# A change to a kernel

A Trainium2 kernel in Tile for eight cores. Each change is traced through the code before it is run; then its result is given, and at the end why.

## The inputs

From the reference program:

~~~python
kernel_name = 'mk_seq_preln_d1_jaxref_r4_71c0b6'
~~~

The reference program's inputs, by name, type and shape, before any split over the cores:

~~~text
L0_attn_X: bfloat16 [8, 512, 256]
L0_attn_Wq: bfloat16 [256, 1024]
L0_attn_Wk: bfloat16 [256, 256]
L0_attn_Wv: bfloat16 [256, 256]
L0_attn_Wo: bfloat16 [1024, 256]
L0_ffn_ln1_g: bfloat16 [256]
L0_ffn_ln1_b: bfloat16 [256]
L0_ffn_w1: bfloat16 [1024, 256]
L0_ffn_b1: bfloat16 [1024]
L0_ffn_ln2_g: bfloat16 [1024]
L0_ffn_ln2_b: bfloat16 [1024]
L0_ffn_w2: bfloat16 [256, 1024]
L0_ffn_b2: bfloat16 [256]
~~~

## The kernel

This version passes the check below.

~~~python
from contextlib import ExitStack
import ml_dtypes
import numpy as np
import concourse.bass as bass
from concourse import mybir
from concourse.libnrt import PhysicalAddress, get_dma_mask_from_physical, logical_to_physical_core_id
BF = mybir.dt.bfloat16
F32 = mybir.dt.float32
ALU = mybir.AluOpType
ACT = mybir.ActivationFunctionType
AX = mybir.AxisListType
ET = mybir.EngineType
NT = 7
QW = 55
KW = 122
EPS = 1e-5
BIG = 1e30
def input_shard_spec():
    return {"L0_attn_X": (("core_a", "core_b", "hbm"), None, None)}
def bcast(ap, dims):
    return bass.AP(tensor=ap.tensor, offset=ap.offset, ap=[ap.ap[0]] + dims)
def kernel(tc, ins, outs):
    nc = tc.nc
    x = ins["L0_attn_X"]
    out = outs[0]
    q = np.arange(64)[:, None]
    k = np.arange(128)[None, :]
    ok0 = k <= q
    ok1 = (k <= q + 64) & ((k < 4) | (k >= q + 1))
    j = k - 4
    ok2 = (j < 0) | ((q <= j) & (j <= q + 63))
    ml = np.stack([np.where(o, 0.0, -BIG) for o in (ok0, ok1, ok2)], 1)
    ml = np.concatenate([ml, ml], 0).astype(ml_dtypes.bfloat16)
    qq = np.arange(512)[:, None]
    kk_ = np.arange(512)[None, :]
    mf = np.where((kk_ <= qq) & ((kk_ < 4) | (kk_ >= qq - 63)), 0.0, -3e38).astype(ml_dtypes.bfloat16)
    ident_d = nc.inline_tensor(np.eye(128).astype(ml_dtypes.bfloat16), name="ident_c")
    ml_d = nc.inline_tensor(ml.reshape(128, 384), name="maskl_c")
    mf_d = nc.inline_tensor(mf, name="maskf_c")
    with (
        tc.sbuf_pool(name="const", bufs=1) as cp,
        tc.sbuf_pool(name="work", bufs=2) as wp,
        tc.psum_pool(name="psum", bufs=1) as pp,
        ExitStack() as es,
    ):
        xt = cp.tile([128, 4, 256], BF, name="xt")
        xv = x[0].rearrange("(i p) d -> p i d", p=128)
        nc.sync.dma_start(out=xt[:, 0:2, :], in_=xv[:, 0:2, :])
        nc.scalar.dma_start(out=xt[:, 2:4, :], in_=xv[:, 2:4, :])
        ident = cp.tile([128, 128], BF, name="ident")
        nc.scalar.dma_start(out=ident[:], in_=ident_d[:, :])
        wk = cp.tile([128, 2, 256], BF, name="wk")
        wv = cp.tile([128, 2, 256], BF, name="wv")
        wq = cp.tile([128, 2, 1024], BF, name="wq")
        nc.scalar.dma_start(out=wk[:], in_=ins["L0_attn_Wk"].rearrange("(k p) n -> p k n", p=128))
        wqv = ins["L0_attn_Wq"].rearrange("(k p) (cc half c d) -> k cc half p c d", p=128, cc=2, half=2, c=4)
        wqd = wq[:].rearrange("p k (cc c half d) -> k cc half p c d", cc=2, half=2, c=4)
        for cc in range(2):
            for half in range(2):
                for kk in range(2):
                    nc.sync.dma_start(out=wqd[kk, cc, half], in_=wqv[kk, cc, half])
        nc.scalar.dma_start(out=wv[:], in_=ins["L0_attn_Wv"].rearrange("(k p) n -> p k n", p=128))
        maskl = cp.tile([128, 3, 128], BF, name="maskl")
        nc.sync.dma_start(out=maskl[:].rearrange("p a b -> p (a b)"), in_=ml_d[:, :])
        pid = nc.gpsimd.partition_id()
        own = cp.tile([128, 512], BF, name="own")
        og = cp.tile([128, 2], BF, name="og")
        nc.gpsimd.dma_start(out=own[:, 0:256], in_=ins["L0_ffn_w1"][bass.ds(pid * 128, 128), :])
        vecs = cp.tile([32, 128], BF, name="vecs")
        nc.vector.memset(vecs[:], 0.0)
        for name, r0, n in (
            ("ln1_g", 0, 2),
            ("ln1_b", 2, 2),
            ("b1", 4, 8),
            ("ln2_g", 12, 8),
            ("ln2_b", 20, 8),
            ("b2", 28, 2),
        ):
            nc.sync.dma_start(
                out=vecs[r0 : r0 + n, :],
                in_=ins["L0_ffn_" + name].rearrange("(n p) -> n p", p=128),
            )
        wo = cp.tile([128, 8, 256], BF, name="wo")
        wov = ins["L0_attn_Wo"].rearrange("(cc half c d) n -> cc half d c n", cc=2, half=2, c=4, d=64)
        for cc in range(2):
            for half in range(2):
                nc.sync.dma_start(
                    out=wo[half * 64 : half * 64 + 64, cc * 4 : cc * 4 + 4, :], in_=wov[cc, half]
                )
        maskf = cp.tile([128, 4, 512], BF, name="maskf")
        nc.sync.dma_start(out=maskf[:], in_=mf_d.rearrange("(i p) n -> p i n", p=128))
        ones = cp.tile([128, 128], BF, name="ones")
        nc.vector.memset(ones[:], 1.0)
        ones32 = cp.tile([128, 128], F32, name="ones32")
        nc.vector.memset(ones32[:], 1.0)
        mhalf = cp.tile([128, 2], F32, name="mhalf")
        nc.vector.memset(mhalf[:], -0.5)
        xT = cp.tile([128, 2, 520], BF, name="xT")
        qT = cp.tile([128, 8, 520], BF, name="qT")
        kp = cp.tile([128, 2, 520], BF, name="kp")
        vn = cp.tile([128, 4, 4, 65], BF, name="vn")
        v = cp.tile([128, 8, 4, 65], BF, name="v")
        rall = cp.tile([128, 9, 2, 4], F32, name="rall")
        w2g = cp.tile([128, 8, 256], BF, name="w2g")
        for t in (xT[:, :, 512:520], qT[:, :, 512:520], kp[:, :, 512:520]):
            nc.vector.memset(t, 0.0)
        for t in (vn[:, :, :, 64:65], rall[:]):
            nc.vector.memset(t, 1.0)
        def warm(n):
            wt = pp.tile([128, 512], F32, name="warm", tag="s", bufs=2)
            for i in range(n):
                nc.tensor.matmul(
                    wt[:], lhsT=ones[:], rhs=bcast(ones[:, 0:1], [[0, 4], [1, 128]]), start=True, stop=True
                )
        wall = cp.tile([128, 8, 772], BF, name="wall")
        mineW = cp.tile([128, 772], BF, name="mineW")
        aall = cp.tile([128, 8, 2], F32, name="aall")
        every = [cp.tile([128, 8, 256], BF, name="every%d" % i) for i in range(4)]
        mine = [cp.tile([128, 256], BF, name="mine%d" % i) for i in range(4)]
        cl = es.enter_context(
            tc.collective(
                replica_groups=[list(range(8))],
                shared_outs=[aall[:], wall[:]] + [e[:] for e in every],
                sems=6,
            )
        )
        st4 = cp.tile([128, 4, 6], F32, name="st4")
        mv4 = cp.tile([128, 4, 2], F32, name="mv4")
        rs4 = cp.tile([128, 4], F32, name="rs4")
        xn = cp.tile([128, 4, 256], BF, name="xn")
        def norm1_stats():
            for h in range(2):
                for i in (2 * h, 2 * h + 1):
                    nc.vector.bn_stats(out=st4[:, i, :], in_=xt[:, i, :])
                for i in (2 * h, 2 * h + 1):
                    nc.vector.bn_aggr(out=mv4[:, i, :], in_=st4[:, i, :])
                rs = rs4[:, 2 * h : 2 * h + 2]
                nc.vector.tensor_scalar(
                    out=rs, in0=mv4[:, 2 * h : 2 * h + 2, 1], scalar1=EPS, scalar2=None, op0=ALU.add
                )
                nc.gpsimd.tensor_tensor(out=rs, in0=rs, in1=mhalf[:], op=ALU.pow)
                if h == 1:
                    nc.gpsimd.dma_start(
                        out=own[:, 256:512].rearrange("p (c h) -> p c h", c=2),
                        in_=ins["L0_ffn_w2"].rearrange("(c p) h -> p c h", p=128)[:, :, bass.ds(pid * 128, 128)],
                    )
        def norm1(h):
            pT = pp.tile([128, 2, 256], BF, name="pT", tag="s", bufs=2)
            for e in range(2):
                i = 2 * h + e
                nc.vector.tensor_scalar(
                    out=xn[:, i, :],
                    in0=xt[:, i, :],
                    scalar1=mv4[:, i, 0:1],
                    scalar2=rs4[:, i : i + 1],
                    op0=ALU.subtract,
                    op1=ALU.mult,
                )
                for c in range(2):
                    nc.tensor.transpose(
                        pT[:, c, e * 128 : e * 128 + 128], xn[:, i, c * 128 : c * 128 + 128], ident[:]
                    )
            dst = xT[:, :, h * 256 : h * 256 + 256]
            if h == 0:
                nc.vector.tensor_copy(out=dst, in_=pT[:])
            else:
                nc.scalar.copy(out=dst, in_=pT[:])
        def queries(h, c):
            pq = pp.tile([128, 2, 256], F32, name="pq", tag="o" if h == 0 and c < 4 else "y", bufs=2)
            for e in range(2):
                for kk in range(2):
                    nc.tensor.matmul(
                        pq[:, e, :],
                        lhsT=wq[:, kk, (c + e) * 128 : (c + e) * 128 + 128],
                        rhs=xT[:, kk, h * 256 : h * 256 + 256],
                        start=kk == 0,
                        stop=kk == 1,
                    )
            dst = qT[:, c : c + 2, h * 256 : h * 256 + 256]
            if h == 1 or c % 4 == 0:
                nc.scalar.copy(out=dst, in_=pq[:])
            else:
                nc.vector.tensor_copy(out=dst, in_=pq[:])
        kA = cp.tile([128, 2, NT, KW], BF, name="kA")
        def keys():
            for cc in range(2):
                pk = pp.tile([128, 512], F32, name="pk", tag="s", bufs=2)
                for kk in range(2):
                    nc.tensor.matmul(
                        pk[:],
                        lhsT=wk[:, kk, cc * 128 : cc * 128 + 128],
                        rhs=xT[:, kk, 0:512],
                        start=kk == 0,
                        stop=kk == 1,
                    )
                if cc == 0:
                    nc.scalar.copy(out=kp[:, cc, 0:512], in_=pk[:])
                else:
                    nc.vector.tensor_copy(out=kp[:, cc, 0:512], in_=pk[:])
            for cc in range(2):
                nc.vector.tensor_copy(out=kA[:, cc, :, 0:4], in_=bcast(kp[:, cc, 0:4], [[0, NT], [1, 4]]))
                nc.vector.tensor_copy(
                    out=kA[:, cc, :, 4:KW], in_=bcast(kp[:, cc, 65:66], [[QW, NT], [1, 118]])
                )
        def vals(t2):
            pv = pp.tile([128, 2, 4, 64], F32, name="pv", tag="o", bufs=2)
            for e in range(2):
                t = t2 * 2 + e
                for kk in range(2):
                    nc.tensor.matmul(
                        pv[:, e, :, :],
                        lhsT=xT[:, kk, t * 128 : t * 128 + 128],
                        rhs=wv[:, kk, :],
                        start=kk == 0,
                        stop=kk == 1,
                    )
            dst = vn[:, t2 * 2 : t2 * 2 + 2, :, 0:64]
            if t2 == 0:
                nc.scalar.copy(out=dst, in_=pv[:])
            else:
                nc.vector.tensor_copy(out=dst, in_=pv[:])
        def windows():
            nc.sync.dma_start(
                out=v[0:4, 1:8].rearrange("p t a b -> p t (a b)"), in_=bcast(vn[0:4, 0], [[0, 7], [1, 260]])
            )
            for t in range(1, 8):
                a = 65 + QW * (t - 1)
                b = min(a + 118, 512)
                m = (a // 128 + 1) * 128
                for lo, hi in ((a, m), (m, b)):
                    if lo < hi:
                        r = 4 + lo - a
                        nc.sync.dma_start(
                            out=v[r : r + hi - lo, t].rearrange("p a b -> p (a b)"),
                            in_=vn[lo % 128 : lo % 128 + hi - lo, lo // 128].rearrange("p a b -> p (a b)"),
                        )
        yT = cp.tile([128, 8, 520], BF, name="yT")
        units = [(0, 0, 64, 0, 64), (0, 1, 128, 64, 64)] + [
            (t, 2, KW - t // 7, 73 + QW * t, QW) for t in range(1, 8)
        ]
        def scores(ui):
            t, mi, nk, q0, nq = units[ui]
            ps = pp.tile([128, 2, 512], F32, name="ps_s", tag="s", bufs=2)
            for half in range(2):
                hs = slice(half * 64, half * 64 + nq)
                nc.tensor.matmul(
                    ps[0:nk, half, 0 : 8 * nq],
                    lhsT=maskl[hs, mi, 0:nk],
                    rhs=bcast(ident[hs, half * 64 : half * 64 + 1], [[0, 8], [1, nq]]),
                    start=True,
                    stop=False,
                )
            for cc in range(2):
                for half in range(2):
                    hs = slice(half * 64, half * 64 + 64)
                    nc.tensor.matmul(
                        ps[0:nk, half, cc * 4 * nq : (cc + 1) * 4 * nq],
                        lhsT=kp[hs, cc, 0:nk] if t == 0 else kA[hs, cc, t - 1, 0:nk],
                        rhs=qT[hs, cc * 4 : cc * 4 + 4, q0 : q0 + nq],
                        start=False,
                        stop=cc == 1,
                    )
            p = wp.tile([128, 2, 512], BF, name="p", bufs=3)
            nc.scalar.activation(
                out=p[0:nk, :, 0 : 8 * nq], in_=ps[0:nk, :, 0 : 8 * nq], func=ACT.Exp, scale=0.125
            )
            return p
        yns = {}
        def values(ui, pm):
            t, mi, nk, q0, nq = units[ui]
            yn = wp.tile([128, 2, 2, 2, 64], BF, name="yn", bufs=4)
            yns[ui] = yn
            pos = []
            if ui >= 7:
                both = pp.tile([128, 2, 512], F32, name="po_s", tag="s", bufs=2)
            for cc in range(2):
                if ui >= 7:
                    po = both[:, cc, 0:260].rearrange("p (a b d) -> p a b d", a=2, b=2)
                else:
                    po = pp.tile([128, 2, 2, 65], F32, name="po", tag="o", bufs=2)
                pos.append(po)
                for half in range(2):
                    for hp in range(2):
                        o = cc * 4 * nq + hp * 2 * nq
                        nc.tensor.matmul(
                            po[0 : 2 * nq, hp, half, :],
                            lhsT=pm[0:nk, half, o : o + 2 * nq],
                            rhs=(v[0:nk, t] if t else vn[0:nk, 0])[:, cc * 2 + half, :],
                            start=True,
                            stop=True,
                        )
            for cc in range(2):
                nc.vector.reciprocal(
                    out=rall[0 : 2 * nq, ui, cc, :].rearrange("p (a b) -> p a b", a=2),
                    in_=pos[cc][0 : 2 * nq, :, :, 64],
                )
            for cc in range(2):
                nc.vector.tensor_tensor(
                    out=yn[0 : 2 * nq, cc].rearrange("p a b d -> p (a b) d"),
                    in0=pos[cc][0 : 2 * nq].rearrange("p a b d -> p (a b) d")[:, :, 0:64],
                    in1=bcast(rall[0 : 2 * nq, ui, cc, :], [[1, 4], [0, 64]]),
                    op=ALU.mult,
                )
        def turn(ui):
            t, mi, nk, q0, nq = units[ui]
            yn = yns[ui]
            py = pp.tile([128, 8 * 64], BF, name="py", tag="y", bufs=2)
            for cc in range(2):
                for hp in range(2):
                    o = (cc * 4 + hp * 2) * nq
                    nc.tensor.transpose(
                        py[:, o : o + 2 * nq],
                        yn[0 : 2 * nq, cc, hp].rearrange("p b d -> p (b d)"),
                        ident[0 : 2 * nq, 0 : 2 * nq],
                    )
            dst = yT[:, :, q0 : q0 + nq]
            pv = py[:, 0 : 8 * nq].rearrange("p (c q) -> p c q", q=nq)
            if ui == 8:
                nc.vector.tensor_copy(out=dst, in_=pv)
            else:
                nc.scalar.copy(out=dst, in_=pv)
        av = cp.tile([128, 2], F32, name="av")
        vc = cp.tile([128, 32], F32, name="vc")
        vcb = cp.tile([128, 32], BF, name="vcb")
        def ternary_sums():
            asum = cp.tile([128, 2], F32, name="asum")
            junk = cp.tile([128, 512], BF, name="junk")
            for i in range(2):
                fs = slice(i * 256, i * 256 + 256)
                nc.vector.scalar_tensor_tensor(
                    out=junk[:, fs],
                    in0=own[:, fs],
                    scalar=-1.0,
                    in1=own[:, fs],
                    op0=ALU.mult,
                    op1=ALU.max,
                    accum_out=asum[:, i : i + 1],
                )
            cl.remote_dma_broadcast_einops(
                aall[:], asum[:], remote_sem=cl.sems[4], repeat="R p f -> S p R f"
            )
            cl.wait_inc(cl.sems[4], 16, acquire=[aall[:]])
        def ternary_weights():
            pa = pp.tile([128, 8, 2], F32, name="pa", tag="y", bufs=2)
            nc.tensor.matmul(
                pa[:].rearrange("p r w -> p (r w)"),
                lhsT=ones32[:],
                rhs=aall[:].rearrange("p r w -> p (r w)"),
                start=True,
                stop=True,
            )
            thr = cp.tile([128, 4], F32, name="thr")
            nc.vector.tensor_reduce(
                out=av[:], in_=pa[:].rearrange("p r w -> p w r"), axis=AX.X, op=ALU.add
            )
            nc.vector.tensor_scalar(
                out=av[:], in0=av[:], scalar1=1.0 / 262144, scalar2=1e-5, op0=ALU.mult, op1=ALU.max
            )
            nc.vector.tensor_scalar(out=thr[:, 0:2], in0=av[:], scalar1=0.5, scalar2=None, op0=ALU.mult)
            nc.vector.tensor_scalar(out=thr[:, 2:4], in0=av[:], scalar1=-0.5, scalar2=None, op0=ALU.mult)
            lo = cp.tile([128, 512], BF, name="lo")
            hi = cp.tile([128, 512], BF, name="hi")
            hls.extend([lo, hi, thr])
        def ternary_split(i):
            lo, hi, thr = hls
            fs = slice(i * 256, i * 256 + 256)
            nc.gpsimd.tensor_scalar(
                out=lo[:, fs], in0=own[:, fs], scalar1=thr[:, 2 + i : 3 + i], scalar2=None, op0=ALU.is_lt
            )
        def ternary_join(i):
            lo, hi, thr = hls
            fs = slice(i * 256, i * 256 + 256)
            nc.vector.scalar_tensor_tensor(
                out=hi[:, fs], in0=own[:, fs], scalar=thr[:, i : i + 1], in1=lo[:, fs], op0=ALU.is_gt, op1=ALU.subtract
            )
        hls = []
        def ternary_turn():
            hi = hls[1]
            pw = pp.tile([128, 512], BF, name="pw", tag="y", bufs=2)
            for c in range(4):
                nc.tensor.transpose(pw[:, c * 128 : c * 128 + 128], hi[:, c * 128 : c * 128 + 128], ident[:])
            nc.scalar.copy(out=mineW[:, 0:512], in_=pw[:])
            ogf = cp.tile([128, 2], F32, name="ogf")
            nc.vector.tensor_scalar(out=ogf[:], in0=og[:], scalar1=av[:, 1:2], scalar2=None, op0=ALU.mult)
            nc.vector.tensor_copy(out=og2[:], in_=ogf[:])
            nc.vector.tensor_scalar(
                out=mineW[:, 512:768], in0=mineW[:, 256:512], scalar1=ogf[:, 0:1], scalar2=None, op0=ALU.mult
            )
        og2 = cp.tile([128, 2], BF, name="og2")
        def ternary_send():
            pcol = pp.tile([128, 2, 2], F32, name="pcol", tag="y", bufs=2)
            for c in range(2):
                nc.tensor.matmul(
                    pcol[:, c, :],
                    lhsT=mineW[:, 256 + c * 128 : 384 + c * 128],
                    rhs=og2[:],
                    start=True,
                    stop=True,
                )
            nc.vector.tensor_copy(out=mineW[:, 768:772], in_=pcol[:].rearrange("p c k -> p (c k)"))
            cl.remote_dma_broadcast_einops(
                wall[:], mineW[:], remote_sem=cl.sems[5], repeat="R p f -> S p R f"
            )
            cl.wait_inc(cl.sems[5], 16, acquire=[wall[:]])
        bfull = cp.tile([128, 256], F32, name="bfull")
        gs = cp.tile([128, 256], F32, name="gs")
        def vectors():
            pvec = pp.tile([128, 32], BF, name="pvec", tag="y", bufs=2)
            nc.tensor.transpose(pvec[:], vecs[:], ident[0:32, 0:32])
            nc.vector.tensor_copy(out=vc[:], in_=pvec[:])
            nc.vector.tensor_copy(out=vcb[:], in_=vc[:])
        cs = cp.tile([128, 4], BF, name="cs")
        def row_sums():
            csf = cp.tile([128, 4], F32, name="csf")
            nc.vector.tensor_reduce(
                out=csf[:], in_=wall[:, :, 768:772].rearrange("p r k -> p k r"), axis=AX.X, op=ALU.add
            )
            cb = csf[:].rearrange("p (c k) -> p c k", k=2)[:, :, 1]
            nc.vector.tensor_tensor(out=cb, in0=cb, in1=vc[:, 28:30], op=ALU.add)
            nc.vector.tensor_copy(out=cs[:], in_=csf[:])
        def rows():
            pgb = pp.tile([128, 2, 256], F32, name="pgb", tag="y", bufs=2)
            for w in range(2):
                for c in range(2):
                    cols = slice(c * 128, c * 128 + 128)
                    nc.tensor.matmul(
                        pgb[:, w, cols],
                        lhsT=bcast(cs[:, c * 2 + w : c * 2 + w + 1], [[0, 128]]),
                        rhs=ident[:],
                        start=True,
                        stop=True,
                    )
            nc.scalar.activation(out=gs[:], in_=pgb[:, 0, :], func=ACT.Copy, scale=1.0 / 1024)
            nc.scalar.copy(out=bfull[:], in_=pgb[:, 1, :])
        def center(eng, jjs):
            for jj in jjs:
                eng.tensor_tensor(
                    out=w2g[:, jj, :], in0=wall[:, jj, 512:768], in1=gs[:], op=ALU.subtract
                )
        yT4 = yT[:, :, 0:512].rearrange("p c (i q) -> p c i q", q=128)
        x2 = cp.tile([128, 4, 256], F32, name="x2")
        zz = cp.tile([128, 4, 256], BF, name="zz")
        hT = cp.tile([128, 2, 512], BF, name="hT")
        uT = cp.tile([128, 8, 4, 129], BF, name="uT")
        nc.vector.memset(uT[:, :, :, 128:129], 1.0)
        pos = {}
        mvs = {}
        def project(i, cs=range(8), into=None):
            if into is not None:
                pos[0] = into
            elif 0 in cs:
                pos[0] = pp.tile([128, 256], F32, name="pw_o", tag="y", bufs=2)
            if 0 in cs:
                nc.tensor.matmul(pos[0][:], lhsT=ident[:], rhs=xt[:, i, :], start=True, stop=False)
            for c in cs:
                nc.tensor.matmul(pos[0][:], lhsT=yT4[:, c, i, :], rhs=wo[:, c, :], start=False, stop=c == 7)
        def stats(i):
            po = pos[0]
            st = wp.tile([128, 6], F32, name="st", bufs=4)
            mv = wp.tile([128, 2], F32, name="mv", bufs=4)
            rs = wp.tile([128, 1], F32, name="rs", bufs=4)
            nc.vector.bn_stats(out=st[:], in_=po[:])
            nc.vector.bn_aggr(out=mv[:], in_=st[:])
            nc.vector.tensor_scalar(
                out=rs[:], in0=mv[:, 1:2], scalar1=1.0 + EPS, scalar2=EPS * EPS, op0=ALU.mult, op1=ALU.add
            )
            nc.gpsimd.tensor_tensor(out=rs[:], in0=rs[:], in1=mhalf[:, 0:1], op=ALU.pow)
            mvs[0] = (mv, rs)
        def keep(i, eng):
            if eng is nc.scalar:
                eng.copy(out=x2[:, i, :], in_=pos[0][:])
            else:
                eng.tensor_copy(out=x2[:, i, :], in_=pos[0][:])
        def standard(i, src, mvr=None):
            mv, rs = mvs[0] if mvr is None else mvr
            nc.vector.tensor_scalar(
                out=zz[:, i, :], in0=src, scalar1=mv[:, 0:1], scalar2=rs[:], op0=ALU.subtract, op1=ALU.mult
            )
        def addb(i):
            nc.gpsimd.tensor_tensor(out=x2[:, i, :], in0=x2[:, i, :], in1=bfull[:], op=ALU.add)
        def turn_hidden(tiles):
            n = len(tiles) * 128
            ts = slice(tiles[0] * 128, tiles[0] * 128 + n)
            for c in range(2):
                pz = pp.tile([128, 256], BF, name="pz", tag="o", bufs=2)
                for e, i in enumerate(tiles):
                    nc.tensor.transpose(
                        pz[:, e * 128 : e * 128 + 128], zz[:, i, c * 128 : c * 128 + 128], ident[:]
                    )
                if c == 0 or tiles[0] == 0:
                    nc.vector.tensor_scalar(
                        out=hT[:, c, ts],
                        in0=pz[:],
                        scalar1=vc[:, c : c + 1],
                        scalar2=vc[:, 2 + c : 3 + c],
                        op0=ALU.mult,
                        op1=ALU.add,
                    )
                else:
                    nc.scalar.activation(
                        out=hT[:, c, ts],
                        in_=pz[:],
                        func=ACT.Identity,
                        scale=vc[:, c : c + 1],
                        bias=vc[:, 2 + c : 3 + c],
                    )
        def gelu_table():
            nc.scalar.activation(out=junk1[:], in_=ones32[0:1, 0:1], func=ACT.Gelu)
        junk1 = cp.tile([1, 1], F32, name="junk1")
        def hidden(tiles, jjs=range(8)):
            n = len(tiles) * 128
            ts = slice(tiles[0] * 128, tiles[0] * 128 + n)
            for jj in jjs:
                pu = pp.tile([128, 256], F32, name="pu", tag="so"[jj % 2] if tiles[0] == 0 else "o", bufs=2)
                for c in range(2):
                    nc.tensor.matmul(
                        pu[:, 0:n],
                        lhsT=wall[:, jj, c * 128 : c * 128 + 128],
                        rhs=hT[:, c, ts],
                        start=c == 0,
                        stop=c == 1,
                    )
                nc.scalar.activation(
                    out=uT[:, jj, tiles[0] : tiles[0] + len(tiles), 0:128],
                    in_=pu[:, 0:n].rearrange("p (e q) -> p e q", q=128),
                    func=ACT.Gelu,
                    scale=av[:, 0:1],
                    bias=vc[:, 4 + jj : 5 + jj],
                )
        def guard():
            ok = cp.tile([128, 72], F32, name="ok")
            cnt = cp.tile([128, 1], F32, name="cnt")
            rf = rall[:].rearrange("p a b c -> p (a b c)")
            nc.vector.tensor_scalar(out=ok[:], in0=rf, scalar1=1e-30, scalar2=None, op0=ALU.is_gt)
            nc.vector.scalar_tensor_tensor(
                out=ok[:], in0=rf, scalar=1e30, in1=ok[:], op0=ALU.is_lt, op1=ALU.mult, accum_out=cnt[:]
            )
            return cnt
        def verdict(cnt):
            bad = cp.tile([1, 1], mybir.dt.int32, name="bad")
            pc = pp.tile([1, 1], F32, name="pc", tag="s", bufs=2)
            nc.tensor.matmul(pc[:], lhsT=cnt[:], rhs=ones32[:, 0:1], start=True, stop=True)
            nc.vector.tensor_scalar(
                out=bad[:], in0=pc[:], scalar1=128 * 72 - 0.5, scalar2=None, op0=ALU.is_lt
            )
            return bad
        def redo(bad, po2):
            flag = nc.values_load(
                bad[0:1, 0:1], engines=[ET.PE, ET.DVE, ET.Activation, ET.Pool, ET.SP], min_val=0, max_val=1
            )
            with tc.If(flag > 0):
                vp = cp.tile([128, 4, 2, 128], BF, name="vp")
                for t in range(4):
                    pv = pp.tile([128, 256], F32, name="pvf", tag="o", bufs=2)
                    for kk in range(2):
                        nc.tensor.matmul(
                            pv[:],
                            lhsT=xT[:, kk, t * 128 : t * 128 + 128],
                            rhs=wv[:, kk, :],
                            start=kk == 0,
                            stop=kk == 1,
                        )
                    nc.vector.tensor_copy(out=vp[:, t].rearrange("p a b -> p (a b)"), in_=pv[:])
                kf = cp.tile([128, 512], BF, name="kf")
                vf = cp.tile([128, 4, 128], BF, name="vf")
                with tc.For_i(0, 2) as cc:
                    nc.vector.tensor_copy(out=kf[:], in_=kp[:, bass.ds(cc, 1), 0:512])
                    nc.vector.tensor_copy(out=vf[:], in_=vp[:, :, bass.ds(cc, 1), :])
                    with tc.For_i(0, 4) as c4:
                        with tc.For_i(0, 4) as i:
                            exact(kf, vf, cc * 4 + c4, i)
                with tc.For_i(0, 2) as i:
                    ii = bass.ds(i, 1)
                    project(ii)
                    stats(ii)
                    keep(ii, nc.vector)
                    standard(ii, x2[:, ii, :])
                project(2, into=po2)
                turn_hidden([0, 1])
                hidden([0, 1], range(4))
        def exact(kf, vf, c, i):
            qf = wp.tile([128, 128], BF, name="qf", bufs=2)
            qv = qT[:, :, 0:512].rearrange("p c (i q) -> p c i q", q=128)
            nc.vector.tensor_copy(out=qf[:], in_=qv[:, bass.ds(c, 1), bass.ds(i, 1), :])
            for half in range(2):
                hs = slice(half * 64, half * 64 + 64)
                ps = pp.tile([128, 512], F32, name="psf", tag="o", bufs=2)
                nc.tensor.matmul(ps[:], lhsT=qf[hs, :], rhs=kf[hs, :], start=True, stop=True)
                sm = wp.tile([128, 512], F32, name="smf", bufs=2)
                mx = wp.tile([128, 4], F32, name="mxf", bufs=2)
                pr = wp.tile([128, 512], BF, name="prf", bufs=2)
                pt = wp.tile([128, 4, 128], BF, name="ptf", bufs=2)
                nc.vector.tensor_tensor(out=sm[:], in0=ps[:], in1=maskf[:, bass.ds(i, 1), :], op=ALU.add)
                nc.vector.tensor_reduce(out=mx[:, 0:1], in_=sm[:], axis=AX.X, op=ALU.max)
                nc.vector.tensor_scalar(
                    out=mx[:, 1:2], in0=mx[:, 0:1], scalar1=-0.125, scalar2=None, op0=ALU.mult
                )
                nc.scalar.activation(
                    out=sm[:], in_=sm[:], func=ACT.Exp, scale=0.125, bias=mx[:, 1:2], accum_out=mx[:, 2:3]
                )
                nc.vector.reciprocal(out=mx[:, 3:4], in_=mx[:, 2:3])
                nc.vector.tensor_scalar(
                    out=pr[:], in0=sm[:], scalar1=mx[:, 3:4], scalar2=None, op0=ALU.mult
                )
                pq = pp.tile([128, 4, 128], BF, name="pqf", tag="s", bufs=2)
                for t in range(4):
                    nc.tensor.transpose(pq[:, t, :], pr[:, t * 128 : t * 128 + 128], ident[:])
                nc.vector.tensor_copy(out=pt[:], in_=pq[:])
                po = pp.tile([128, 128], F32, name="pof", tag="s", bufs=2)
                for t in range(4):
                    nc.tensor.matmul(po[:], lhsT=vf[:, t, :], rhs=pt[:, t, :], start=t == 0, stop=t == 3)
                yv = yT[hs, :, 0:512].rearrange("p c (i q) -> p c i q", q=128)
                nc.vector.tensor_copy(out=yv[:, bass.ds(c, 1), bass.ds(i, 1), :], in_=po[hs, :])
        def final_gram(pg, i, jjs=range(8)):
            for jj in jjs:
                nc.tensor.matmul(
                    pg, lhsT=uT[:, jj, i, 0:128], rhs=uT[:, jj, i, :], start=jj == 0, stop=jj == 7
                )
        def final_out(pf, i, jjs=range(8)):
            for jj in jjs:
                nc.tensor.matmul(
                    pf, lhsT=uT[:, jj, i, 0:128], rhs=w2g[:, jj, :], start=jj == 0, stop=jj == 7
                )
        def final_stats(pgs):
            sc = wp.tile([128, 5, 2], F32, name="sc", bufs=4)
            n = len(pgs)
            for k, pg in enumerate(pgs):
                jk = wp.tile([128, 128], F32, name="jk", bufs=2)
                nc.vector.tensor_scalar(
                    out=sc[:, 1, k : k + 1], in0=pg[:, 128:129], scalar1=1.0 / 1024, scalar2=None, op0=ALU.mult
                )
                nc.vector.scalar_tensor_tensor(
                    out=jk[:],
                    in0=pg[:, 0:128],
                    scalar=1.0 / 1024,
                    in1=ident[:],
                    op0=ALU.mult,
                    op1=ALU.mult,
                    accum_out=sc[:, 0, k : k + 1],
                )
            nc.vector.tensor_tensor(out=sc[:, 2, 0:n], in0=sc[:, 1, 0:n], in1=sc[:, 1, 0:n], op=ALU.mult)
            nc.vector.scalar_tensor_tensor(
                out=sc[:, 3, 0:n], in0=sc[:, 0, 0:n], scalar=EPS, in1=sc[:, 2, 0:n], op0=ALU.add, op1=ALU.subtract
            )
            nc.gpsimd.tensor_tensor(out=sc[:, 4, 0:n], in0=sc[:, 3, 0:n], in1=mhalf[:, 0:n], op=ALU.pow)
            return [sc[:, 4, k : k + 1] for k in range(n)]
        def final_add(pf, rstd, i):
            nc.vector.scalar_tensor_tensor(
                out=mine[i][:], in0=pf, scalar=rstd, in1=x2[:, i, :], op0=ALU.mult, op1=ALU.add
            )
        def send(i):
            ov = out[:, i * 128 : i * 128 + 128, :].rearrange("r p d -> p r d")
            for arm in tc.SwitchCoreId([ET.Pool, ET.SP]):
                lg = arm.logical
                rank = lg % 8
                if rank == 0:
                    n = 0
                    for r in range(1, 8):
                        s = logical_to_physical_core_id(lg + r, arm.node_id_4, trn_type="TRN2")
                        n += bin(get_dma_mask_from_physical(s, arm.pa.phys)).count("1")
                    nc.sync.dma_start(out=ov[:, 0, :], in_=mine[i][:])
                    cl.wait_inc(cl.sems[i], n, acquire=[every[i][:]])
                    nc.sync.dma_start(out=ov[:, 1:8, :], in_=every[i][:, 1:8, :])
                else:
                    dst = PhysicalAddress.from_phys(
                        logical_to_physical_core_id(lg - rank, arm.node_id_4, trn_type="TRN2")
                    )
                    cl.remote_dma(
                        every[i][:, rank, :],
                        mine[i][:],
                        remote_sem=cl.sems[i],
                        pid=dst.pnc,
                        routing_id=dst.rid,
                        dma_engine_mask=get_dma_mask_from_physical(arm.pa.phys, dst.phys),
                    )
        with tc.manual_schedule():
            warm(10)
            norm1_stats()
            for k, name in enumerate(("ln2_g", "ln2_b")):
                nc.gpsimd.dma_start(
                    out=og[:, k : k + 1],
                    in_=ins["L0_ffn_" + name].rearrange("(p o) -> p o", o=1)[bass.ds(pid * 128, 128), :],
                )
            norm1(0)
            queries(0, 0)
            norm1(1)
            queries(0, 2)
            queries(0, 4)
            queries(0, 6)
            ternary_sums()
            keys()
            vals(0)
            ps = {}
            for ui in range(9):
                ps[ui] = scores(ui)
                if ui == 0:
                    vals(1)
                    windows()
                if ui == 1:
                    ternary_weights()
                    ternary_split(0)
                    ternary_split(1)
                if ui < 4:
                    queries(1, ui * 2)
                if ui == 2:
                    vectors()
                    ternary_join(0)
                    ternary_join(1)
                if ui == 3:
                    ternary_turn()
                if ui == 4:
                    ternary_send()
                    project(0, range(4))
                if ui == 5:
                    project(0, range(4, 8))
                if ui == 6:
                    keep(0, nc.scalar)
                if ui == 7:
                    row_sums()
                    project(1)
                    stats(1)
                if ui >= 1:
                    values(ui - 1, ps[ui - 1])
                if ui == 8:
                    rows()
                if ui >= 2:
                    turn(ui - 2)
                if ui == 5:
                    stats(0)
                if ui == 6:
                    standard(0, x2[:, 0, :])
                if ui == 7:
                    keep(1, nc.scalar)
            standard(1, x2[:, 1, :])
            center(nc.gpsimd, range(6))
            values(8, ps[8])
            turn(7)
            gelu_table()
            turn_hidden([0, 1])
            project(2)
            po2 = pos[0]
            cnt = guard()
            turn(8)
            bad = verdict(cnt)
            hidden([0, 1], range(4))
        redo(bad, po2)
        with tc.manual_schedule():
            pos[0] = po2
            stats(2)
            mvr2 = mvs[0]
            keep(2, nc.scalar)
            project(3)
            stats(3)
            hidden([0, 1], [4, 5])
            standard(2, x2[:, 2, :], mvr2)
            standard(3, pos[0][:])
            center(nc.gpsimd, [6, 7])
            hidden([0, 1], range(6, 8))
            pg0 = pp.tile([128, 129], F32, name="pg", tag="y", bufs=2)
            pfg = pp.tile([128, 2, 512], F32, name="pfg", tag="s", bufs=2)
            pf0, pg1 = pfg[:, 0, 0:256], pfg[:, 1, 0:129]
            for jj in range(6):
                final_gram(pg0[:], 0, [jj])
                final_gram(pg1, 1, [jj])
            turn_hidden([2, 3])
            final_gram(pg0[:], 0, [6, 7])
            final_gram(pg1, 1, [6, 7])
            addb(0)
            rstd01 = final_stats([pg0[:], pg1])
            addb(1)
            nc.vector.tensor_tensor(out=x2[:, 3, :], in0=pos[0][:], in1=bfull[:], op=ALU.add)
            hidden([2, 3], [0, 1])
            pf1 = pp.tile([128, 256], F32, name="pf", tag="s", bufs=2)
            final_out(pf0, 0, range(3))
            hidden([2, 3], [2])
            final_out(pf0, 0, range(3, 6))
            hidden([2, 3], [3])
            final_out(pf0, 0, range(6, 8))
            final_add(pf0, rstd01[0], 0)
            send(0)
            hidden([2, 3], [4])
            final_out(pf1[:], 1, range(3))
            hidden([2, 3], [5])
            final_out(pf1[:], 1, range(3, 5))
            hidden([2, 3], [6])
            final_out(pf1[:], 1, range(5, 7))
            hidden([2, 3], [7])
            final_out(pf1[:], 1, [7])
            final_add(pf1[:], rstd01[1], 1)
            addb(2)
            send(1)
            pg2 = pp.tile([128, 129], F32, name="pg", tag="y", bufs=2)
            pg3 = pp.tile([128, 129], F32, name="pg", tag="y", bufs=2)
            pf2 = pp.tile([128, 256], F32, name="pf", tag="s", bufs=2)
            pf3 = pp.tile([128, 256], F32, name="pf", tag="s", bufs=2)
            final_gram(pg2[:], 2)
            rstd2 = final_stats([pg2[:]])
            final_out(pf2[:], 2)
            final_add(pf2[:], rstd2[0], 2)
            send(2)
            final_gram(pg3[:], 3)
            rstd3 = final_stats([pg3[:]])
            final_out(pf3[:], 3)
            final_add(pf3[:], rstd3[0], 3)
            send(3)
~~~

## The check

Each version is built for the chip and then run in the instruction-level simulator with its race detector on. The run must end, and the outputs must be finite and agree with the reference within bounds. A version can fail by a data race, a semaphore race, a deadlock, NaN or inf, wrong values, a read of memory that it has not written, or a refusal by the build. The simulator fills memory that was never written with NaN and refuses most reads of bytes that still belong to an earlier tile. Tile gives a tile its slot at its first write; tiles of one tag take their slots in the order in which the code first writes them, while other ready work may be reordered; a deadlock over slots is found when the kernel is built.

## Change 1, to the kernel above

~~~diff
--- before.py
+++ after.py
@@ -507,11 +507,11 @@
         def gelu_table():
             nc.scalar.activation(out=junk1[:], in_=ones32[0:1, 0:1], func=ACT.Gelu)
         junk1 = cp.tile([1, 1], F32, name="junk1")
-        def hidden(tiles, jjs=range(8)):
+        def hidden(tiles, jjs=range(8), tags="o"):
             n = len(tiles) * 128
             ts = slice(tiles[0] * 128, tiles[0] * 128 + n)
             for jj in jjs:
-                pu = pp.tile([128, 256], F32, name="pu", tag="so"[jj % 2] if tiles[0] == 0 else "o", bufs=2)
+                pu = pp.tile([128, 256], F32, name="pu", tag=tags[jj % len(tags)], bufs=2)
                 for c in range(2):
                     nc.tensor.matmul(
                         pu[:, 0:n],
@@ -544,7 +544,7 @@
                 out=bad[:], in0=pc[:], scalar1=128 * 72 - 0.5, scalar2=None, op0=ALU.is_lt
             )
             return bad
-        def redo(bad, po2):
+        def redo(bad, p23):
             flag = nc.values_load(
                 bad[0:1, 0:1], engines=[ET.PE, ET.DVE, ET.Activation, ET.Pool, ET.SP], min_val=0, max_val=1
             )
@@ -575,9 +575,10 @@
                     stats(ii)
                     keep(ii, nc.vector)
                     standard(ii, x2[:, ii, :])
-                project(2, into=po2)
+                project(2, into=p23[:, 0, 0:256])
+                project(3, into=p23[:, 1, 0:256])
                 turn_hidden([0, 1])
-                hidden([0, 1], range(4))
+                hidden([0, 1], range(3))
         def exact(kf, vf, c, i):
             qf = wp.tile([128, 128], BF, name="qf", bufs=2)
             qv = qT[:, :, 0:512].rearrange("p c (i q) -> p c i q", q=128)
@@ -602,11 +603,11 @@
                 nc.vector.tensor_scalar(
                     out=pr[:], in0=sm[:], scalar1=mx[:, 3:4], scalar2=None, op0=ALU.mult
                 )
-                pq = pp.tile([128, 4, 128], BF, name="pqf", tag="s", bufs=2)
+                pq = pp.tile([128, 4, 128], BF, name="pqf", tag="y", bufs=2)
                 for t in range(4):
                     nc.tensor.transpose(pq[:, t, :], pr[:, t * 128 : t * 128 + 128], ident[:])
                 nc.vector.tensor_copy(out=pt[:], in_=pq[:])
-                po = pp.tile([128, 128], F32, name="pof", tag="s", bufs=2)
+                po = pp.tile([128, 128], F32, name="pof", tag="o", bufs=2)
                 for t in range(4):
                     nc.tensor.matmul(po[:], lhsT=vf[:, t, :], rhs=pt[:, t, :], start=t == 0, stop=t == 3)
                 yv = yT[hs, :, 0:512].rearrange("p c (i q) -> p c i q", q=128)
@@ -737,57 +738,58 @@
             turn(7)
             gelu_table()
             turn_hidden([0, 1])
-            project(2)
-            po2 = pos[0]
+            p23 = pp.tile([128, 2, 512], F32, name="p23", tag="s", bufs=2)
+            po2, po3 = p23[:, 0, 0:256], p23[:, 1, 0:256]
+            project(2, into=po2)
             cnt = guard()
             turn(8)
             bad = verdict(cnt)
-            hidden([0, 1], range(4))
-        redo(bad, po2)
+            hidden([0, 1], range(3), "so")
+            project(3, into=po3)
+        redo(bad, p23)
         with tc.manual_schedule():
             pos[0] = po2
             stats(2)
             mvr2 = mvs[0]
-            keep(2, nc.scalar)
-            project(3)
+            pos[0] = po3
             stats(3)
-            hidden([0, 1], [4, 5])
-            standard(2, x2[:, 2, :], mvr2)
-            standard(3, pos[0][:])
+            hidden([0, 1], range(3, 8), "so")
+            standard(2, po2, mvr2)
+            standard(3, po3)
             center(nc.gpsimd, [6, 7])
-            hidden([0, 1], range(6, 8))
             pg0 = pp.tile([128, 129], F32, name="pg", tag="y", bufs=2)
-            pfg = pp.tile([128, 2, 512], F32, name="pfg", tag="s", bufs=2)
-            pf0, pg1 = pfg[:, 0, 0:256], pfg[:, 1, 0:129]
-            for jj in range(6):
+            pg1 = pp.tile([128, 129], F32, name="pg", tag="y", bufs=2)
+            for jj in range(4):
                 final_gram(pg0[:], 0, [jj])
-                final_gram(pg1, 1, [jj])
+                final_gram(pg1[:], 1, [jj])
             turn_hidden([2, 3])
-            final_gram(pg0[:], 0, [6, 7])
-            final_gram(pg1, 1, [6, 7])
+            final_gram(pg0[:], 0, range(4, 8))
+            final_gram(pg1[:], 1, range(4, 8))
             addb(0)
-            rstd01 = final_stats([pg0[:], pg1])
+            rstd01 = final_stats([pg0[:], pg1[:]])
             addb(1)
-            nc.vector.tensor_tensor(out=x2[:, 3, :], in0=pos[0][:], in1=bfull[:], op=ALU.add)
+            nc.vector.tensor_tensor(out=x2[:, 2, :], in0=po2, in1=bfull[:], op=ALU.add)
+            nc.vector.tensor_tensor(out=x2[:, 3, :], in0=po3, in1=bfull[:], op=ALU.add)
+            pf0 = pp.tile([128, 256], F32, name="pf", tag="s", bufs=2)
+            final_out(pf0[:], 0, range(2))
             hidden([2, 3], [0, 1])
+            final_out(pf0[:], 0, range(2, 4))
+            hidden([2, 3], [2])
+            final_out(pf0[:], 0, range(4, 6))
+            hidden([2, 3], [3])
+            final_out(pf0[:], 0, range(6, 8))
+            final_add(pf0[:], rstd01[0], 0)
+            send(0)
             pf1 = pp.tile([128, 256], F32, name="pf", tag="s", bufs=2)
-            final_out(pf0, 0, range(3))
-            hidden([2, 3], [2])
-            final_out(pf0, 0, range(3, 6))
-            hidden([2, 3], [3])
-            final_out(pf0, 0, range(6, 8))
-            final_add(pf0, rstd01[0], 0)
-            send(0)
             hidden([2, 3], [4])
-            final_out(pf1[:], 1, range(3))
+            final_out(pf1[:], 1, range(2))
             hidden([2, 3], [5])
-            final_out(pf1[:], 1, range(3, 5))
+            final_out(pf1[:], 1, range(2, 4))
             hidden([2, 3], [6])
-            final_out(pf1[:], 1, range(5, 7))
+            final_out(pf1[:], 1, range(4, 6))
             hidden([2, 3], [7])
-            final_out(pf1[:], 1, [7])
+            final_out(pf1[:], 1, range(6, 8))
             final_add(pf1[:], rstd01[1], 1)
-            addb(2)
             send(1)
             pg2 = pp.tile([128, 129], F32, name="pg", tag="y", bufs=2)
             pg3 = pp.tile([128, 129], F32, name="pg", tag="y", bufs=2)
~~~

### Trace

1. Hunks, in order.
- `hidden` gains `tags="o"`; `pu` takes `tags[jj % len(tags)]`.
- `redo` takes `p23`, and rebuilds projections 2 and 3 into `p23[:, 0, 0:256]` and `p23[:, 1, 0:256]`, then `hidden([0, 1], range(3))`.
- `exact`: `pqf` moves from tag s to y, `pof` from s to o.
- First schedule: `p23` [128,2,512] F32 in tag s; `project(2, into=po2)`, `hidden(..., range(3), "so")`, `project(3, into=po3)`.
- Second schedule: `keep(2)`, the old `project(3)` and `addb(2)` go; the standards read PSUM; `pg1` gets its own y tile; `pf0` becomes a plain s tile; gram and output ranges are recut.

2. PSUM size. Tag s is sized by `ps_s`, 2·512·4 = 4096 bytes, two banks, times 2 bufs = 4 banks. Tag o has largest tile 2048 bytes, 2 banks. Tag y likewise, 2 banks. The total stays at 8. `p23` is 4096 bytes, `pqf` 1024, `pof` 512, `pg1` 516, so no tag grows.

3. Can the s tag deadlock, since `p23` stays live across `redo`? First writes in s run: `ps_s` for unit 8, `po_s` for 7 and 8, `p23`, `pc`, pu0, pu2, then pu4, pu6, `pf0`, `pf1`, `pf2`, `pf3`. `p23` needs one of the last two slots: `ps_s` 8 goes free once Exp and the value matmuls are past it, and `po_s` 8 after the DVE multiply in `values(8)`. Both precede and need nothing of `p23`. `pc` takes the other slot; its input `cnt` is DVE work issued after that multiply.

4. If slots went strictly in rotation, pu0 would want the slot of `p23`, whose last use comes later. Does the passing code settle this? There, `project(0)` at ui 4 holds a y slot until `keep(0)` at ui 6, while `turn(2)` and `turn(3)` each write a y tile before that release. Two successors in rotation would already need the held slot. So a freed slot is taken, and pc, pu0, pu2 cycle through the one beside `p23`: pc is freed by the DVE compare, pu0 by its Gelu, pu2 by its Gelu. PE stalls between them but nothing waits backward. The same holds for pu4 and pu6.

5. Tags o and y inside `redo`. `psf` (o) is read by the `sm` add before `pqf` (y) and `pof` (o) are written; `pof` is read by the copy to `yT`. At most two o tiles overlap. `project(ii)` takes one y tile per trip. No y tile lives across the If now: po2 left y, and `py` 8 is drained by its copy. `redo` uses no s tile except `p23`, so its one free neighbour is untouched.

6. Are the inputs of the early `project(3)` written? It reads `yT4[:, c, 3, :]`, columns 384 to 511. The turn of unit 6 covers 348 to 402, unit 7 403 to 457, unit 8 458 to 512. `turn(8)` precedes `verdict` and `project(3)` in the code, so every column has its writer. `project(2)` reads 256 to 383; unit 6 was turned at ui 8. `turn(7)` and earlier precede it.

7. Accumulation bits. `p23[:, 0, ...]` starts at byte 0 and `p23[:, 1, ...]` at byte 2048: separate banks. The Trainium skill's page on PSUM states that a `first_mm` matmul clears bits over the output's 2 KiB bank only, so project(3)'s start does not harm po2. In `redo` each rewrite starts with its own `start=True`. `pg0` and `pg1`, interleaved for jj 0..3, now sit in two y slots, each a bank; jj 4..7 continue with `start=False`, stop at 7. `pf0` spans 2+2+2+2 = 8 chunks, `pf1` also.

8. Do `hidden` ranges cover all jj? Before the If: 0, 1, 2 in tags s, o, s. In the If: 0..2 again in o after `turn_hidden([0, 1])` refreshed `hT`. After it: 3..7 in o, s, o, s, o, reading `hT` columns 0 to 255. All eight `uT` chunks are written before the first gram, in either branch.

9. Names. `project` with `into` puts an AP in `pos[0]`, and `pos[0][:]`/`po[:]` slice an AP again, as `values` slices its `po` views. After `redo`, `pos[0] = po2`, `stats(2)`, `mvr2` saved, `pos[0] = po3`, `stats(3)`; `mvs[0]` is then tile 3's pair, which `standard(3, po3)` takes by default. `st`, `mv`, `rs` have 4 bufs, so both pairs stay live. No `pfg` reference remains.

10. Removed `keep(2)`: who now writes `x2[:, 2, :]`? The new `tensor_tensor(out=x2[:, 2, :], in0=po2, in1=bfull[:])` on VectorE, which includes the bias that `addb(2)` added. The only reader is `final_add(..., 2)`, later. `bfull` was written in `rows()` at ui 8. Tile 3 is the same with po3. Each of these instructions has one PSUM tensor input, within the skill's limit of one for VectorE; writes go to SBUF, in `zz` bf16 and `x2` fp32. GpSimd touches only `rs`, `x2`, `bfull`, `mhalf`.

11. Tail slots. `pg0`, `pg1` occupy y until `final_stats` reads them; `pg2` is first written after. `pf0` takes the slot pu6 left or that of `p23`, whose last reads are the two x2 adds on VectorE. Those adds wait for `final_stats` in queue order, itself waiting on grams placed before `pf0` on PE: no cycle. `pf1` takes the other slot; `pf2` and `pf3` follow `final_add` of 0 and 1.

12. Zone between engines. `standard(2, po2)` on VectorE and PE's later matmuls into pu tiles touch different banks; reuse of `p23` by a pf tile waits on its release, which depends on every accessor. `turn_hidden([2, 3])` reads `zz` 2 and 3 after both standards, by tracked dependence.

13. Weighing: the riskiest access is `p23`, held in s across the If while pc and four pu tiles pass through the single remaining slot. It is closed by the move of `pqf` and `pof` out of s and by each pu's own Gelu freeing the slot. Values, coverage and banks agree, so the forecast is a pass, with slot handling as the remaining doubt.

Verdict before the run: it passes the check (chance of passing: 88 in 100).

### Result

The version passed the check.

## Why change 1 passed

A near version deadlocked:

~~~text
concourse.bass_interp.DeadlockException: Deadlock detected!
Tile pof_827 (needed by I-769, BassTileLoopBlock from kernel.py::566) is waiting for a slot of tag 's' of pool 'psum' (bufs=2); only 1 of that tag's slots is held (by p23_689), but this control-flow block can't start until as many are free as its body uses.
If the tiles on a line above must be live at the same time, raise bufs= for their tag or give some of them another tag.
Core 0, ins I-857, BassTileLoopBlock from kernel.py::572 deadlocked waiting for instruction I-856, InstTensorCopy from kernel.py::614 to complete in instruction I-857
[cut]
~~~

From that version to this one:

~~~diff
--- before.py
+++ after.py
@@ -508,9 +508,9 @@
             nc.scalar.activation(out=junk1[:], in_=ones32[0:1, 0:1], func=ACT.Gelu)
         junk1 = cp.tile([1, 1], F32, name="junk1")
-        def hidden(tiles, jjs=range(8)):
+        def hidden(tiles, jjs=range(8), tags="o"):
             n = len(tiles) * 128
             ts = slice(tiles[0] * 128, tiles[0] * 128 + n)
             for jj in jjs:
-                pu = pp.tile([128, 256], F32, name="pu", tag="so"[jj % 2] if tiles[0] == 0 else "o", bufs=2)
+                pu = pp.tile([128, 256], F32, name="pu", tag=tags[jj % len(tags)], bufs=2)
                 for c in range(2):
                     nc.tensor.matmul(
@@ -608,5 +608,5 @@
                     nc.tensor.transpose(pq[:, t, :], pr[:, t * 128 : t * 128 + 128], ident[:])
                 nc.vector.tensor_copy(out=pt[:], in_=pq[:])
-                po = pp.tile([128, 128], F32, name="pof", tag="s", bufs=2)
+                po = pp.tile([128, 128], F32, name="pof", tag="o", bufs=2)
                 for t in range(4):
                     nc.tensor.matmul(po[:], lhsT=vf[:, t, :], rhs=pt[:, t, :], start=t == 0, stop=t == 3)
@@ -745,5 +745,5 @@
             turn(8)
             bad = verdict(cnt)
-            hidden([0, 1], range(3))
+            hidden([0, 1], range(3), "so")
             project(3, into=po3)
         redo(bad, p23)
@@ -754,5 +754,5 @@
             pos[0] = po3
             stats(3)
-            hidden([0, 1], range(3, 8))
+            hidden([0, 1], range(3, 8), "so")
             standard(2, po2, mvr2)
             standard(3, po3)
~~~

The place most easily broken is `redo`: `p23` stays in tag "s" across it, because `stats(2)` and both `standard` calls read it afterwards.

The rule is in the message: a control-flow block cannot start "until as many are free as its body uses". In the near version `exact` wrote `pof` in tag "s" once per `half`, so one trip writes two, and bufs=2. `p23_689` held one slot and is not released until after the blocks. The loop I-769 therefore waited for ever.

Now `po = pp.tile([128, 128], F32, name="pof", tag="o", bufs=2)` shares o with `psf`; `pqf` is in y. No tile of o or y is live across `redo`: `pz` and `pu` are released by their readers, and `py` by its copy.

The other s user in the near `redo` was `hidden`, whose `"so"[jj % 2] if tiles[0] == 0` put pu0 and pu2 in s. The default `tags="o"` removes it. Of these two the message names only `pof`, with the loop that holds it; whether `pu` alone, outside that loop, would also have deadlocked was not run.

In the passing kernel before the change `pqf` and `pof` stood in s, protected because the carried `po2` was a `pw_o` tile of tag y.

On a chip. No chip run of this version is shown, and a pass in the simulator leaves that open.

The trace in hindsight. Step 5 decided it: "`redo` uses no s tile except `p23`". It did not state the block-start rule, which makes one free neighbour insufficient for a block whose body uses two slots of s and does not use `p23`; step 13 credits the move of `pqf` and `pof`, and step 8 puts the `redo` pu tiles in o.

Step 3 is false in "`ps_s` 8 goes free once Exp and the value matmuls are past it": only the Exp reads `ps_s`; the matmuls read `p`.

Step 10 is false in "GpSimd touches only `rs`, `x2`, `bfull`, `mhalf`": `center(nc.gpsimd, ...)` reads `wall` and `gs` and writes `w2g`, and `final_stats` runs its power on `sc` there.

The pass settles step 13's slot doubt: `p23` in s beside `pc` and the pu tiles builds. Step 4 inferred the builder's slot choice from `project(0)`.

To carry over. When a change carries a PSUM tile across an If or loop under a different tag, count how many slots of that tag every block inside uses, helper calls included: for a block that does not use the carried tile itself, all of them must be free beside that tile before the block starts.
